# A change to a kernel

A Trainium2 kernel in raw Bass. Each change is traced through the code before it is run; then its result is given, and at the end why.

## The inputs

From the reference program:

~~~python
kernel_name = 'mk_early_fusion_d1_tok_img768_r4_c4f79b'
~~~

The reference program's inputs, by name, type and shape:

~~~text
x: float32 [4, 3, 96, 96]
txt: float32 [4, 512, 192]
L0_tok_curve: int32 [256, 2]
L0_tok_proj_w: float32 [192, 3]
L0_tok_proj_b: float32 [192]
L0_attn_Wq: float32 [192, 768]
L0_attn_Wk: float32 [192, 768]
L0_attn_Wv: float32 [192, 384]
L0_attn_Wg: float32 [192, 384]
L0_attn_Wo: float32 [384, 192]
L0_attn_gn_weight: float32 [384]
L0_attn_gn_bias: float32 [384]
L0_ffn_P: float32 [8, 192, 16]
L0_ffn_C: float32 [8, 64, 16]
L0_ffn_W1: float32 [8, 64, 16, 32]
L0_ffn_b1: float32 [8, 64, 32]
L0_ffn_W2: float32 [8, 64, 32, 16]
L0_ffn_b2: float32 [8, 64, 16]
L0_ffn_G1: float32 [128, 64]
L0_ffn_g1b: float32 [64]
L0_ffn_G2: float32 [64, 192]
L0_ffn_g2b: float32 [192]
~~~

## The kernel

This version passes the check below. Parts that the changes do not touch are left out, as marked.

~~~python
from contextlib import ExitStack
import concourse.bass as bass
from concourse import mybir
F32 = mybir.dt.float32
BF16 = mybir.dt.bfloat16
I32 = mybir.dt.int32
ALU = mybir.AluOpType
ACT = mybir.ActivationFunctionType
AXX = mybir.AxisListType.X
P = 128
B, CIN, IMG = 4, 3, 96
NPATCH, TXT, D = 256, 512, 192
# ... lines 13 to 15 left out
TILES = B * CH
PAIRS = TILES // 2
# ... lines 18 to 21 left out
S, R, M, TOPK, HID, GH = 8, 16, 64, 4, 32, 64
BLK = 512
NBLK = B * T // BLK
NIT = NBLK * 4
# ... lines 26 to 28 left out
GROUPS = NIT * 8
JBANK, PBANK, TBANK, WBANK, YBANK = 2, 3, 4, 5, 7
# ... lines 31 to 35 left out
def fused_layer(nc, t):
# ... lines 37 to 42 left out
    with ExitStack() as ctx:
# ... lines 44 to 50 left out
        ident = sb("ident", [P, P])
# ... lines 52 to 60 left out
        cblk = sb("cblk", [P, S * M])
# ... lines 62 to 77 left out
        with ExitStack() as region:
# ... lines 79 to 87 left out
            zp2 = alloc(region, "zp2", [P, 3, BLK], BF16)
# ... lines 89 to 140 left out
            xim = t1q[0:IMG, :, :, :].rearrange("p h a n -> p (h a n)")[:, 0:B * CIN * IMG]
            picked = pT[:, :, :, :].rearrange("p a h d -> p (a h d)")[:, 0:B * CIN * IMG]
        with ExitStack() as region:
            w1st = alloc(region, "w1st", [P, S, M * HID], BF16)
            ring = alloc(region, "ring", [P, RING, BLK])
            wbc = alloc(region, "wbc", [P, 4, 2, BLK])
            wT_odd = alloc(region, "wT_odd", [P, 4, BLK])
            w2cur = alloc(region, "w2cur", [P, 8, 4, 32])
            b2w = alloc(region, "b2w", [P, S, 32])
            sel = alloc(region, "sel", [P, 2, P], BF16)
            zq = (ring[:, 8:13, :].rearrange("p a n -> p (a n)").bitcast(BF16)[:, 0:9 * BLK]
                  .rearrange("p (b k n) -> p b k n", b=3, k=3))
        gap_x = ctx.enter_context(nc.sbuf_tensor("region_x", [P, 24352], F32))
        del gap_a, gap_b, gap_x
        ps = ctx.enter_context(nc.psum_tensor("ps", [P, 8 * 512], F32))
# ... lines 156 to 162 stand in the diff
                 "x2_d x2_t x2_e z_s z_e z_hi z_r z_mid z_lo b_hi b_r b_mid "
                 "w_stored r_stored zst_ld wst_ld spread0 spread1 spread2 spread3 w2_lo w2_hi s_full s_copied t_full wT_done "
                 "t_top t_mr p_dist e_done n_done p_em p_w hi_done r_done mid_done lo_done "
                 "duo_full duo_gelu duo_w duo_done two_full two_gelu two_done tri_full tri_gelu tri_done "
                 "second_done y_kept u_full u_done o_full "
                 "ready w1_lo fin_h stored").split()
        s = {n: sem(n) for n in names}
        lent = "t_mr p_dist p_w lo_done p_em n_done".split()
        def sums_before(k):
            return 2 * (k - k // CH)
        def flips(k):
            return k < CH - 1
        def attention_over(eng):
            eng.wait_ge(s["o_out"], TILES)
            eng.wait_ge(s["g_out"], TILES)
            eng.wait_ge(s["st_out"], sums_before(PAIRS))
        def gates_of(tile):
            blk, col = divmod(tile, 4)
            return (wT_odd if blk % 2 else wT_even)[:, :, col * P:col * P + P]
        def z_parts_of(blk):
            return zp2[:, :, :] if blk == 2 else zp[:, :, :]
        def dist_of(tile):
            return dist2[:, tile % 2, :] if tile >= LEAD else dist[:, :]
# ... lines 186 to 191 stand in the diff
        def outs(a, b, step=1):
            half = a // HALF
            return (oT_a, oT_b)[half][:, a - half * HALF:b - half * HALF:step, :, :]
        def gated(a, b):
            half = a // HALF
            return (gate_a, gate_b)[half][:, a - half * HALF:b - half * HALF, :, :]
        def place(g):
            i, n = divmod(g, 8)
            return i, n, i // 4, (i // 2) % 2, i % 2
        def load_w1(eng, a):
            lo = 4 * a
            what = "ld_scr1" if a else "ld_scr0"
            for n, k in enumerate((0, 1, 0, 2, 0, 1)):
                eng.dma_start(w1st[R * n:R * n + R, lo:lo + 4, :],
                              w1_parts[k, 4 * a * R:4 * a * R + 4 * R, :]
                              .rearrange("(s r) n -> r s n", r=R)).then_inc(s[what], 16)
            for k in range(3):
                eng.dma_start(w1st[96 + k:97 + k, lo:lo + 4, :],
                              b1_parts[k, 64 * a:64 * a + 64, :]
                              .rearrange("(o s a) n -> o s (a n)", o=1, s=4)).then_inc(s[what], 16)
        @block.sync
        def _(sp):
            sp.dma_start(xim.rearrange("p (n x) -> p n x", x=IMG),
                         t["x"].rearrange("b c y x -> y (b c) x")).then_inc(s["ld_img"], 16)
            sp.dma_start(curve_bc[:, :, :], _bcast(t["curve"], IMG)).then_inc(s["ld_row"], 16)
            sp.dma_start(iota_p[:, :], t["iota_p"]).then_inc(s["ld_row"], 16)
            sp.dma_start(curve_n[:, :, :], t["curve"].rearrange("(n p) c -> p n c", p=P)).then_inc(s["ld_col"], 16)
            sp.dma_start(iota_x[:, :], t["iota_x"]).then_inc(s["ld_col"], 16)
            sp.dma_start(ident[:, :], t["ident"]).then_inc(s["ld_wblk"], 16)
            sp.dma_start(wblk[:, :], t["wblk"]).then_inc(s["ld_wblk"], 16)
# ... lines 222 to 225 left out
            for b in range(B):
                first = 12 * (b // 2) + 4 + b % 2
                sp.dma_start(h[:, first:first + 7:2, :],
                             t["txt"][b].rearrange("(c p) e -> p c e", p=P)).then_inc(s["ld_text"], 16)
            load_wcat("ld_q", 0, QK)
            sp.dma_start(rope[:, 0:2, :, :], t["rope"][:, 0:2, :, :]).then_inc(s["ld_rope0"], 16)
            load_wcat("ld_k", QK, 2 * QK)
            sp.dma_start(vscale[:, :, :], t["vscale"]).then_inc(s["ld_small"], 16)
            sp.dma_start(causal[:, :], t["causal"]).then_inc(s["ld_small"], 16)
            sp.dma_start(halves[:, :], t["halves"]).then_inc(s["ld_small"], 16)
            load_wcat("ld_vg", 2 * QK, 2 * QK + 2 * HV)
            sp.dma_start(oscale[:, :, :, :], t["oscale"]).then_inc(s["ld_osc"], 16)
            sp.dma_start(rope[:, 2:CH, :, :], t["rope"][:, 2:CH, :, :]).then_inc(s["ld_rope1"], 16)
            for dst, src in ((gnw[:, :], t["gnw"]), (gnb[:, :], t["gnb"]),
                             (wo[:, :, :], t["wo"].rearrange("(c p) e -> p c e", p=P)),
                             (pw[:, 0, :], t["pw"][0:P, :]), (pw[0:D2, 1, :], t["pw"][P:D, :]),
                             (cblk[:, :], t["cblk"])):
                sp.dma_start(dst, src).then_inc(s["ld_mid"], 16)
            sp.dma_start(w1f[:, :], t["w1"]).then_inc(s["ld_w1"], 16)
            sp.dma_start(b1f[:, :], t["b1"]).then_inc(s["ld_w1"], 16)
            sp.dma_start(w_parts[:, :, :, :, :, 3, :].rearrange("a j t r m n -> (a j t r m) n").bitcast(F32),
                         t["zeros"].to_broadcast([S * M // 2, B * T // 2])).then_inc(s["zeroed"], 16)
            sp.wait_ge(s["w1_lo"], 1)
            for k in range(3):
                sp.dma_start(w1_parts[k], w1p[:, k, :]).then_inc(s["st_w1"], 16)
                sp.dma_start(b1_parts[k], b1p[:, k, :]).then_inc(s["st_w1"], 16)
            def store_z(blk):
                sp.wait_ge(s["z_lo"], blk + 1)
                sp.dma_start(z_parts[:, :, blk * BLK:blk * BLK + BLK].rearrange("k p n -> p k n"),
                             z_parts_of(blk)).then_inc(s["st_z"], 16)
            def store_rows(tile):
                sp.wait_ge(s["wT_done"], tile + 1)
                blk, col = divmod(tile, 4)
                for jj in range(2):
                    sp.dma_start(w_rows[:, :, blk, jj, col * P:col * P + P].rearrange("a m n -> m a n"),
                                 gates_of(tile)[M * jj:M * jj + M, 1:4:2, :]).then_inc(s["r_stored"], 16)
            def store_gates(tile):
                sp.wait_ge(s["lo_done"], LENT + tile + 1)
                for k in range(3):
                    sp.dma_start(w_parts[:, :, :, :, :, k, tile * P:tile * P + P].rearrange("g j t r m n -> (j t r m) g n"),
                                 wp_of(tile)[:, k, :, :]).then_inc(s["w_stored"], 16)
            def load_z(m):
# ... lines 268 to 270 left out
                if a == 0:
                    sp.wait_ge(s["st_z"], 16 * blk + 16)
# ... lines 273 to 276 left out
            def load_gates(i):
                _, _, blk, a, kt = place(8 * i)
                sp.wait_ge(s["w_stored"], 48 * min(TILES, 4 * blk + 4))
# ... lines 280 to 295 left out
                    sp.wait_ge(s["tri_done"], g - 3)
                m = 32 * kt + 4 * n
                sp.dma_start(wbc[:, g % 4, :, :].rearrange("p j n -> p (j n)"),
                             w_rows[a, m:m + 4, blk, :, :].rearrange("m j n -> m (j n)")
                             .rearrange("(o m) n -> o m n", o=1).to_broadcast([HID, 4, 2 * BLK])).then_inc(s[f"spread{g % 4}"], 16)
            def store_out(blk):
                sp.wait_ge(s["fin_h"], 2 * blk + 2)
                for x in range(2):
                    sp.dma_start(out[2 * (blk // 3) + x, (blk % 3) * 2 * P:(blk % 3) * 2 * P + 2 * P, :]
                                 .rearrange("(k p) e -> p k e", p=P),
                                 h[:, blk * 4 + x:blk * 4 + 4:2, :]).then_inc(s["stored"], 16)
            store_rows(0)
            store_gates(0)
            store_rows(1)
# ... lines 310 to 333 stand in the diff
            sp.wait_ge(s["st_z"], 16)
            load_z(0)
# ... lines 336 to 349 stand in the diff
                if n == 2 and i + 1 < NIT and (i + 1) % 4 != 0:
                    load_gates(i + 1)
                if n == 4 and i + 1 < NIT and (i + 1) % 4 == 0:
                    load_gates(i + 1)
                if n == 3 and i % 2 == 0 and i + 2 < NIT:
                    load_z(i // 2 + 1)
                if n == 5 and i % 4 == 1 and i > 1:
                    store_out(i // 4 - 1)
                if n in (1, 2) and i == 0:
                    store_z(n)
                if n >= 3 and i == 1:
                    dst, src = finals[n - 3]
                    sp.dma_start(dst, src).then_inc(s["ld_final"], 16)
                if n == 0 and i == 2:
                    sp.dma_start(g2b[:, :], t["g2"][GH:GH + 1, :].to_broadcast([P, D])).then_inc(s["ld_bias"], 16)
# ... lines 365 to 368 left out
                if i % 2 == 0 and n == 7 and tile < TILES:
                    store_rows(tile - 1)
                if i % 2 == 1 and tile <= TILES:
                    if n == 0:
                        store_gates(tile - 2)
                    if n == 1:
                        store_rows(tile - 1)
                    if n == 2:
                        store_gates(tile - 1)
# ... lines 378 to 380 left out
        def _(pe):
            def keep_warm(n, to):
                for _ in range(n):
                    pe.matmul(bank(to), vn[:, 0, 0:2, :].rearrange("p e v -> p (e v)"),
                              vn[:, :, :, :].rearrange("p a e v -> p (a e v)")[:, 0:512], start=True, stop=True)
            pe.wait_ge(s["fill_set"], 1)
            keep_warm(3, 7)
            pe.wait_ge(s["ld_img"], 16)
            pe.wait_ge(s["hot"], 1)
            for n in range(2):
# ... lines 391 to 393 left out
                mm.then_inc(s["seen"], 1)
            def turn_pix(n):
                pe.wait_ge(s["picked_s"], n + 1)
                pe.transpose(bank(6 + n, 0, P, 0, B * CIN + 1), pix[:, n, :], ident[:, :]).then_inc(s["pix_t"], 1)
            def image(n, k):
                pe.wait_ge(s["pixt_s"], n + 1)
                pe.matmul(bank(2 * n + k, 0, 384), pixT[:, n, :], wblk[:, 384 * k:384 * k + 384],
                          start=True, stop=True).then_inc(s["img"], 1)
            keep_warm(2, 7)
            pe.wait_ge(s["ld_wblk"], 16 * 2)
            turn_pix(0)
            image(0, 0)
            turn_pix(1)
            image(1, 0)
            image(0, 1)
            image(1, 1)
            keep_warm(2, 4)
            def xn_turn(k):
                pe.wait_ge(s["xn_d"], k + 1)
                for n in range(4):
                    mm = pe.transpose(bank(7, n * P, n * P + P), xn[:, n, :], ident[:, :])
                mm.then_inc(s["xn_t"], 1)
            def whole(to, k, x, col, n):
                for a in range(0, n, 512):
                    w = min(512, n - a)
                    pe.matmul(bank(to + a // 512, 0, w), xnT[:, k % 2, x, :], wcat[:, 0, col + a:col + a + w],
                              start=True, stop=False)
            def rest(to, step, k, col, n):
                for a in range(0, n, 512):
                    w = min(512, n - a)
                    for x in range(2):
                        mm = pe.matmul(bank(to + step * x + a // 512, 0, w), xnT[D2 * x:D2 * x + D2, k % 2, 2 + x, :],
# ... lines 426 to 447 left out
            def keys(k):
                if k == 0:
                    pe.wait_ge(s["ld_k"], 16 * 3)
# ... lines 451 to 457 left out
            def values(k):
                if k == 0:
                    pe.wait_ge(s["ld_vg"], 16 * 3)
# ... lines 461 to 478 left out
            def turn(k, x):
# ... lines 480 to 487 left out
                for e in range(H):
                    col = 4 * 512 + (x * H + e) * P
                    mm = pe.transpose(ps[:, col:col + P], t1k[:, x, e, :], ident[:, :])
# ... lines 491 to 507 left out
            def turn_state(k):
                pe.wait_ge(s["st_out"], 2 * k + 2)
                pe.wait_ge(s["xn_e"], k + 3)
                for x in range(2):
                    v = state[:, 0, x, :, :].rearrange("p h v -> p (h v)")
                    for g in range(VP):
                        mm = pe.transpose(bank(7 - x, g * P, g * P + P), v[:, g * P:g * P + P], ident[:, :])
# ... lines 515 to 525 left out
            def outputs(k, x):
                pe.wait_ge(s["m"], 2 * k + x + 1)
                if k % CH:
                    pe.wait_ge(s["st_out"], sums_before(k))
                if 0 < k < CH:
                    pe.wait_ge(s["flip_s"], 2 * k)
                for g in range(VP):
                    for part in range(2 if k % CH else 1):
                        for e in range(2):
                            o = bank(4 + x, g * P, g * P + P, e * DV, e * DV + DV)
                            if part == 0:
                                mm = pe.matmul(o, vn[:, x, 2 * g + e, :], pT[:, x, 2 * g + e, :], start=True,
                                               stop=(k % CH == 0))
                            else:
                                mm = pe.matmul(o, state[:, 1 if k < CH else k % 2, x, 2 * g + e, :], qT[:, (2 * g + e) // 3, (2 * g + e) % 3 * 2 + x, :],
                                               start=False, stop=True)
                mm.then_inc(s["at_full"], 1)
            def gn_mean(bb, to):
                pe.wait_ge(s["ld_small"], 16 * 3)
                pe.wait_ge(s["gn_in"], bb + 1)
                pe.matmul(bank(to, 0, 12), halves[:, :], gmv[:, 2 * bb:2 * bb + 2, :, :].rearrange("p b g k -> p (b g k)"),
                          start=True, stop=True).then_inc(s["gn_m"], 1)
            def gn_spread(bb, to):
                pe.wait_ge(s["gn_dev"], bb + 1)
                pe.matmul(bank(to, 0, 6), halves[:, :], gtmp[:, 1, :, :].rearrange("p b g -> p (b g)"),
                          start=True, stop=True).then_inc(s["gn_v"], 1)
            def wo_pair(k, to):
                if k >= PAIRS // 2:
                    pe.wait_ge(s["yg_t"], k - PAIRS // 2 + 1)
                elif k % 2:
                    pe.wait_ge(s["yg_o"], k // 2 + 1)
                else:
                    pe.wait_ge(s["yg_e"], k // 2 + 1)
                v = outs(2 * k, 2 * k + 2)
                for x in range(2):
                    for g in range(VP):
                        mm = pe.matmul(bank(to, x * D, x * D + D), v[:, x, g, :], wo[:, g, :], start=(g == 0),
                                       stop=(g == VP - 1))
                mm.then_inc(s["wo_s"], 1)
            def turn_x2(k, to):
                pe.wait_ge(s["x2_d"], k + 1)
                for x in range(2):
                    n = 2 * (k % 2) + x
                    pe.transpose(bank(to, x * P, x * P + P), x2[:, n, 0:P], ident[:, :])
                    mm = pe.transpose(bank(to, 256 + x * P, 256 + x * P + P, 0, D2), x2[:, n, P:D], ident[:, :])
                mm.then_inc(s["x2_t"], 1)
            def project_z(blk, to):
                pe.wait_ge(s["x2_e"], 2 * blk + 2)
                pe.matmul(bank(to), pw[:, 0, :], x2T[:, 0, :], start=True, stop=False)
                pe.matmul(bank(to), pw[0:D2, 1, :], x2T[0:D2, 1, :], start=False, stop=True).then_inc(s["z_s"], 1)
            def scores(tile, to):
                mm = pe.matmul(bank(to), zT[:, tile * P:tile * P + P], cblk[:, :], start=True, stop=True)
                mm.then_inc(s["s_full"], 1)
            def turn_gates(tile, to):
                pe.wait_ge(s["p_w"], LENT + tile + 1)
                for g in range(4):
                    mm = pe.transpose(bank(to, g * P, g * P + P),
                                      wn[:, 2 * g:2 * g + 2, :].rearrange("p s m -> p (s m)"), ident[:, :])
                mm.then_inc(s["t_full"], 1)
            xn_turn(0)
            pe.wait_ge(s["image"], 4)
            pe.wait_ge(s["ld_q"], 16 * 3)
            for k in range(PAIRS):
# ... lines 589 to 594 left out
                if k == 11:
                    pe.wait_ge(s["res"], 5)
                    turn_gates(1, 7)
# ... lines 598 to 609 left out
                if k == 11:
                    pe.wait_ge(s["wT_done"], 2)
# ... lines 612 to 619 left out
                if k == 7:
                    gn_spread(0, 7)
                if k == 8:
                    pe.wait_ge(s["ld_mid"], 16 * 6)
                    wo_pair(0, 7)
                if k == 9:
                    project_z(0, 7)
                if k == 10:
                    pe.wait_ge(s["s_copied"], 2)
                    wo_pair(3, 7)
                if k == 11:
                    pe.wait_ge(s["s_copied"], 3)
                    wo_pair(5, 7)
                if last:
# ... lines 634 to 636 left out
                    outputs(p, 0)
                    outputs(p, 1)
                if k == 8:
                    pe.wait_ge(s["res"], 1)
                    wo_pair(1, 7)
# ... lines 642 to 644 left out
                if k == 10:
                    pe.wait_ge(s["res"], 4)
                    turn_gates(0, 7)
                values(k)
                if k + 1 < PAIRS:
                    if k == 7:
                        pe.wait_ge(s["gn_var"], 1)
                    if k == 8:
                        pe.wait_ge(s["res"], 2)
                    if k == 9:
                        pe.wait_ge(s["s_copied"], 1)
                    if k == 10:
                        pe.wait_ge(s["wT_done"], 1)
                    xn_turn(k + 1)
                gates(k)
                if k == 9:
                    pe.wait_ge(s["xn_e"], 11)
                    wo_pair(2, 7)
                if k == 10:
                    pe.wait_ge(s["xn_e"], 12)
                    wo_pair(4, 7)
# ... lines 666 to 674 stand in the diff
            turn_gates(2, 1)
            pe.wait_ge(s["res"], 6)
# ... lines 677 to 698 stand in the diff
            scores(LEAD, PBANK)
            pe.wait_ge(s["wT_done"], 4)
            wo_pair(9, 1)
            pe.wait_ge(s["res"], 7)
            wo_pair(10, 4)
            pe.wait_ge(s["res"], 8)
            wo_pair(11, 5)
# ... lines 706 to 712 stand in the diff
                to = (0, 1, JBANK, TBANK)[j]
                col = kt * (32 * HID) + n * P
                return pe.matmul(bank(to), w1st[0:99, 4 * a + j, col:col + P], zst[0:99, (i // 2) % 2, j, :],
                                 start=True, stop=True)
            def duo_firsts(g):
                if g % 16 == 0:
# ... lines 719 to 724 stand in the diff
                first(g, 1).then_inc(s["duo_full"], 1)
            def tri_first(g):
                if g > 0:
                    pe.wait_ge(s["tri_gelu"], g)
                else:
                    pe.wait_ge(s["res"], PAIRS - 1)
                first(g, 3).then_inc(s["tri_full"], 1)
            def two_first(g):
                if g > 0:
                    pe.wait_ge(s["two_done"], g)
                first(g, 2).then_inc(s["two_full"], 1)
            def duo_gates(g):
                i, n, blk, a, kt = place(g)
                if n == 0:
                    pe.wait_ge(s["wst_ld"], 48 * (i + 1))
                if g > 0:
                    pe.wait_ge(s["duo_done"], g)
                else:
                    pe.wait_ge(s["res"], PAIRS)
# ... lines 744 to 748 left out
            def second(g):
# ... lines 750 to 754 left out
                if n == 0 and kt == 0:
                    pe.wait_ge(s["wT_done"], 4 * blk + 4)
# ... lines 757 to 770 left out
            def first_final(blk, to):
                if blk == 0:
                    pe.wait_ge(s["ld_final"], 16 * 5)
                pe.wait_ge(s["y_kept"], 2 * blk + 2)
                for a in range(2):
                    for half in range(2):
                        mm = pe.matmul(bank(to, 0, 2 * P, GH * half, GH * half + GH), g1[:, a, :],
# ... lines 778 to 780 left out
            def second_final(blk, half, to):
# ... lines 782 to 784 left out
                for n in range(2):
                    mm = pe.matmul(bank(to, n * D, n * D + D), uT[GH * half:GH * half + GH, n * P:n * P + P],
# ... lines 787 to 792 left out
            for g in range(GROUPS):
                i, n = divmod(g, 8)
                tile = i + LEAD
                if i in (4, 8, 12):
                    later = i // 4 + 2
                    if n == 0:
                        pe.wait_ge(s["wT_done"], tile - 1)
                        pe.wait_ge(s["s_copied"], tile + 1)
                        turn_x2(2 * later, PBANK)
                    if n == 1:
                        pe.wait_ge(s["x2_e"], 2 * later + 1)
                        turn_x2(2 * later + 1, PBANK)
                    if n == 2:
                        project_z(later, PBANK)
                    if n == 4:
                        pe.wait_ge(s["z_e"], later + 1)
                if n == 4 and tile + 1 < TILES:
# ... lines 810 to 815 stand in the diff
                    tri_first(g + 1)
                if i % 2 == 0 and tile < TILES:
                    if n == 5:
                        pe.wait_ge(s["s_copied"], min(TILES, tile + 2))
                        turn_gates(tile - 1, PBANK)
                    if n == 7:
                        pe.wait_ge(s["wT_done"], tile)
                        turn_gates(tile, PBANK)
                if g >= 2 and g % 16 != 2:
                    second(g - 2)
                if i % 4 == 1 and i > 1:
                    if n == 0:
                        pe.wait_ge(s["wT_done"], min(TILES, tile))
                        first_final(i // 4 - 1, PBANK)
                    if n == 2:
                        second_final(i // 4 - 1, 0, PBANK)
                    if n == 3:
                        second_final(i // 4 - 1, 1, PBANK)
                if g + 1 < GROUPS:
# ... lines 835 to 838 left out
            second(GROUPS - 2)
            second(GROUPS - 1)
            first_final(NBLK - 1, PBANK)
            pe.wait_ge(s["duo_done"], GROUPS)
# ... lines 843 to 845 left out
        def _(act):
            act.wait_ge(s["fill_set"], 1)
            act.activation(act_carrier[:, :], act_carrier[:, :], ACT.Sqrt)
            def pix_out(n):
                act.wait_ge(s["pix_t"], n + 1)
                act.copy(pixT[:, n, :], bank(6 + n, 0, P, 0, B * CIN + 1)).then_inc(s["pixt_s"], 1)
            def image_out(m, n, k):
                act.wait_ge(s["img"], m)
                act.copy(h[:, 12 * k + 2 * n:12 * k + 2 * n + 2, :],
                         bank(2 * n + k, 0, 384).rearrange("p (b e) -> p b e", b=2)).then_inc(s["image"], 1)
# ... lines 856 to 905 left out
                for x in range(2):
                    tile = 2 * k + x
                    mm = act.activation(x2[:, 2 * (k % 2) + x, :], h[:, tile, :], ACT.Identity,
                                        bias=shift[:, tile:tile + 1], scale=rstd[:, tile:tile + 1])
                mm.then_inc(s["x2_d"], 1)
            def x2_out(k, at):
                act.wait_ge(s["x2_t"], k + 1)
                if k > 1:
                    act.wait_ge(s["z_s"], k // 2)
                col = (k % 2) * 2 * P
                act.copy(x2T[:, 0, col:col + 2 * P], bank(at, 0, 2 * P))
                act.copy(x2T[0:D2, 1, col:col + 2 * P], bank(at, 2 * P, 4 * P, 0, D2)).then_inc(s["x2_e"], 1)
            def z_out(blk, at):
                act.wait_ge(s["z_s"], blk + 1)
# ... lines 920 to 925 stand in the diff
            def z_mid(blk):
                act.wait_ge(s["z_r"], blk + 1)
                act.copy(z_parts_of(blk)[:, 1, :], zr[:, :]).then_inc(s["z_mid"], 1)
            def copy_scores(tile, at):
                act.wait_ge(s["s_full"], tile + 1)
                act.wait_ge(s["t_mr"], LENT + tile)
                act.wait_ge(s["p_dist"], LENT + tile)
                act.copy(sc[:, :, 0:M], bank(at).rearrange("p (s m) -> p s m", m=M)).then_inc(s["s_copied"], 1)
            def exps(tile):
                act.wait_ge(s["p_dist"], LENT + tile + 1)
                act.activation(dist[:, :], dist[:, :], ACT.Exp).then_inc(s["e_done"], 1)
            def pair_exps(tile):
                act.wait_ge(s["p_dist"], LENT + tile + 1)
                if tile == LEAD:
# ... lines 940 to 943 left out
            def keep_gates(tile, at):
                act.wait_ge(s["t_full"], tile + 1)
                if tile >= 8:
                    act.wait_ge(s["r_stored"], 32 * (tile - 7))
                    act.wait_ge(s["lo_done"], LENT + tile - 7)
                act.copy(gates_of(tile), bank(at).rearrange("p (g n) -> p g n", g=4)).then_inc(s["wT_done"], 1)
# ... lines 950 to 952 left out
            act.activation(act_carrier[:, :], ident[:, 0:1], ACT.Silu)
            for k in range(PAIRS):
# ... lines 955 to 963 left out
                if k == 11:
                    keep_gates(1, 7)
# ... lines 966 to 969 left out
                if k == 1:
                    act.wait_ge(s["ld_w1"], 32)
# ... lines 972 to 987 left out
                if k == 10:
# ... lines 989 to 991 left out
                    keep_gates(0, 7)
# ... lines 993 to 997 left out
                if k + 1 < PAIRS:
                    xn_out(k + 1)
                if k == 6:
                    act.wait_ge(s["st_w1"], 96)
                for x in range(2):
                    act.wait_ge(s["g_full"], k + 1)
                    act.activation(gated(2 * k + x, 2 * k + x + 1).rearrange("p o g n -> p (o g n)"), bank(2 + x, 0, 384),
                                   ACT.Silu).then_inc(s["g_out"], 1)
                if k == 8:
                    ln_root(3, 0, 4)
            keep(PAIRS - 1, 0)
            copy_scores(3, 0)
            keep(PAIRS - 1, 1)
            exps(3)
            ln_root(4, 4, 12)
# ... lines 1013 to 1021 stand in the diff
            z_out(1, 7)
            x2_out(4, 2)
            x2_out(5, 3)
            normed(1, 1)
            copy_scores(4, 0)
            z_out(2, 7)
            z_high(1)
            z_high(2)
            act.activation(act_carrier[:, :], ident[:, 0:1], ACT.Gelu_apprx_tanh)
            z_mid(1)
            copy_scores(LEAD, PBANK)
            z_mid(2)
            def keep_y(m):
                act.wait_ge(s["second_done"], 16 * m + 16)
# ... lines 1036 to 1038 left out
            def final_gelu(blk, at):
                act.wait_ge(s["u_full"], blk + 1)
                if blk == 0:
                    act.wait_ge(s["ld_final"], 16 * 5)
# ... lines 1043 to 1046 left out
            for g in range(GROUPS):
# ... lines 1048 to 1053 left out
                if i % 2 == 0 and n == 6 and tile < TILES:
                    keep_gates(tile - 1, PBANK)
                if i % 2 == 1 and n == 0 and tile <= TILES:
                    keep_gates(tile - 1, PBANK)
# ... lines 1058 to 1063 left out
                if i in (4, 8, 12):
                    later = i // 4 + 2
                    if n == 0:
                        x2_out(2 * later, PBANK)
                    if n == 1:
                        x2_out(2 * later + 1, PBANK)
                    if n == 2:
                        z_out(later, PBANK)
# ... lines 1072 to 1074 left out
                if n == 1 and i % 4 == 1 and i > 1:
                    final_gelu(i // 4 - 1, PBANK)
# ... lines 1077 to 1080 left out
                if n == 4 and tile + 1 < TILES:
                    copy_scores(tile + 1, PBANK)
            keep_y(2 * NBLK - 1)
            final_gelu(NBLK - 1, PBANK)
        @block.vector
        def _(dve):
# ... lines 1087 to 1092 left out
            dve.wait_ge(s["ld_row"], 16 * 2)
            dve.tensor_scalar(row_hot[:, :], curve_bc[:, :, 1], iota_p[0:IMG, 0:1], None, ALU.is_equal).then_inc(s["hot"], 1)
            dve.wait_ge(s["ld_col"], 16 * 2)
# ... lines 1096 to 1099 left out
            for n in range(2):
                dve.wait_ge(s["seen"], n + 1)
# ... lines 1102 to 1105 left out
                dve.tensor_reduce(pix[:, n, 0:B * CIN], picked.rearrange("p (n x) -> p n x", x=IMG), AXX,
                                  ALU.add).then_inc(s["picked_s"], 1)
                dve.wait_ge(s["picked_s"], n + 1)
# ... lines 1109 to 1112 left out
            dve.wait_ge(s["ld_text"], 64)
            tile_stats(texts[0:6])
            dve.wait_ge(s["image"], 2)
            tile_stats(range(4))
            def variances(a, b):
                st = stats[:, a:b, :]
                l0, l1, l2 = lns[:, 0, a:b], lns[:, 1, a:b], lns[:, 2, a:b]
                link(dve.tensor_tensor(l0, st[:, :, 1], st[:, :, 4], ALU.add))
                link(dve.tensor_scalar(mean[:, a:b], l0, 0.5, None, ALU.mult))
                link(dve.tensor_tensor(l1, st[:, :, 1], st[:, :, 4], ALU.subtract))
                link(dve.tensor_tensor(l0, l1, l1, ALU.mult))
                link(dve.tensor_tensor(l1, st[:, :, 2], st[:, :, 5], ALU.add))
                link(dve.tensor_scalar(l1, l1, 1.0 / D, EPS, ALU.mult, ALU.add))
                dve.scalar_tensor_tensor(l2, l0, 0.25, l1, ALU.mult, ALU.add).then_inc(s["ln_var"], 1)
# ... lines 1127 to 1129 left out
            def shifts(n, a, b):
                inverses(n, a, b)
                dve.scalar_tensor_tensor(shift[:, a:b], mean[:, a:b], -1.0, rstd[:, a:b], ALU.mult,
                                         ALU.mult).then_inc(s["ln_done"], 1)
            dve.wait_ge(s["st1"], 10)
            variances(0, 4)
# ... lines 1136 to 1147 left out
            dve.wait_ge(s["image"], 4)
# ... lines 1149 to 1151 left out
            variances(4, TILES)
            inverses(2, 4, TILES)
            dve.wait_ge(s["ld_rope0"], 16)
            def rotate_queries(k, x):
# ... lines 1156 to 1160 left out
                if k == 2 and x == 1:
                    dve.wait_ge(s["ld_rope1"], 16)
# ... lines 1163 to 1178 left out
            def values(k, x):
                dve.wait_ge(s["v_full"], k + 1)
                if k == 0:
                    dve.wait_ge(s["ld_small"], 16 * 3)
# ... lines 1183 to 1219 left out
            def mask(k, x):
                dve.wait_ge(s["sc"], 2 * k + 2)
                if k > 0:
                    dve.wait_ge(s["at_full"], 2 * (k - 1) + x + 1)
                col = 4 * 512 + x * QK
                dve.tensor_tensor(pT[:, x, :, :], ps[:, col:col + QK].rearrange("p (h n) -> p h n", n=P),
                                  _mid(causal[:, :], H), ALU.mult).then_inc(s["m"], 1)
            def outputs(k, x):
                dve.wait_ge(s["at_full"], 2 * k + x + 1)
                if k == 0:
                    dve.wait_ge(s["ld_osc"], 16)
                dve.tensor_tensor(outs(2 * k + x, 2 * k + x + 1).rearrange("p o g n -> p (o g n)"), bank(4 + x, 0, HV),
                                  oscale[:, k % CH, :, :].rearrange("p g n -> p (g n)"), ALU.mult).then_inc(s["o_out"], 1)
# ... lines 1233 to 1256 left out
            def gn_scale(bb):
                dve.wait_ge(s["gn_std"], bb + 1)
                dve.wait_ge(s["ld_mid"], 16 * 6)
# ... lines 1260 to 1264 left out
            def gate_mul(k):
# ... lines 1266 to 1271 left out
                if k < PAIRS // 2:
# ... lines 1273 to 1288 left out
            def row_stats(k):
                dve.wait_ge(s["res"], k + 1)
                dve.bn_stats(stats[:, 2 * k, :], h[:, 2 * k, :])
                dve.bn_stats(stats[:, 2 * k + 1, :], h[:, 2 * k + 1, :]).then_inc(s["st2"], 1)
# ... lines 1293 to 1338 left out
            for k in range(PAIRS):
                p = k - 1
                last = p >= 0
                if k + 1 < PAIRS:
                    xn_make(k + 1)
                if k == 9:
                    shifts(3, 0, 4)
# ... lines 1346 to 1352 left out
                if last:
                    mask(p, 0)
                    mask(p, 1)
# ... lines 1356 to 1386 left out
                if last:
                    outputs(p, 0)
                    if p % CH < CH - 1:
                        add_sums(p, 0)
                    outputs(p, 1)
# ... lines 1392 to 1397 left out
                if k == 6:
                    dve.wait_ge(s["st_w1"], 96)
# ... lines 1400 to 1402 left out
                if k == 6:
                    gn_aggr(0)
                if k == 7:
                    gn_scale(0)
                if k == 8:
                    row_stats(0)
                    row_stats(1)
                    dve.wait_ge(s["st2"], 2)
                    variances(0, 4)
                if k == 9:
                    dve.wait_ge(s["wo_s"], 2)
                    dve.memset(sc[:, :, M:M + 4], FILLER)
                    largest(0, 0, S)
                if k == 11:
# ... lines 1417 to 1432 stand in the diff
            gn_aggr(1)
            gn_dev(1, 6)
            gn_var(1, 6)
            gn_scale(1)
            normed(6, 6)
            gate_mul(6)
            normed(7, 8)
            gate_mul(7)
            gate_mul(8)
            largest(4, 0, S)
            gate_mul(9)
            mark(4, 0, S)
            residual(6, 4)
            gate_mul(10)
# ... lines 1447 to 1459 left out
            for g in range(GROUPS):
# ... lines 1461 to 1475 left out
                if i % 4 == 1 and i > 1 and n in (2, 3):
                    finish(i // 4 - 1, n - 2, PBANK)
# ... lines 1478 to 1480 left out
                if i == 2 and n == 3:
                    row_stats(10)
                    row_stats(11)
                    dve.wait_ge(s["st2"], PAIRS)
                    variances(12, 24)
                if i == 2 and n == 4:
                    shifts(5, 12, 24)
# ... lines 1488 to 1501 left out
        def _(pool):
            pool.memset(act_carrier[:, :], 1.0)
            pool.memset(vn[:, :, :, :], 0.0).then_inc(s["fill_set"], 1)
# ... lines 1505 to 1516 left out
            def swapped_queries(k, x):
                pool.wait_ge(s["sq"], 2 * k + x + 1)
                if k == 0 and x == 0:
                    pool.wait_ge(s["ld_rope0"], 16)
                if k == 2 and x == 0:
                    pool.wait_ge(s["ld_rope1"], 16)
# ... lines 1523 to 1545 left out
                pool.tensor_tensor(z_parts_of(blk)[:, 2, :], zr[:, :], z_parts_of(blk)[:, 1, :], ALU.subtract).then_inc(s["z_lo"], 1)
            def distances(tile):
                pool.wait_ge(s["p_em"], LENT + before(tile))
                pool.wait_ge(s["n_done"], LENT + before(tile) * 2)
                pool.wait_ge(s["t_top"], tile * 2 + 2)
                pool.wait_ge(s["s_copied"], tile + 1)
                pool.tensor_tensor(dist_of(tile)[:, 0:S * M].rearrange("p (s m) -> p s m", m=M), sc[:, :, 0:M],
                                   _last(top8[:, :, 0], M), ALU.subtract)
                pool.tensor_tensor(dist_of(tile)[:, S * M:].rearrange("p (s k) -> p s k", k=TOPK), top8[:, :, 0:TOPK],
                                   _last(top8[:, :, 0], TOPK), ALU.subtract).then_inc(s["p_dist"], 1)
            def weights(tile):
                pool.wait_ge(s["p_em"], LENT + tile + 1)
                pool.wait_ge(s["n_done"], LENT + tile * 2 + 2)
                if tile > 0:
                    pool.wait_ge(s["t_full"], tile)
# ... lines 1561 to 1567 stand in the diff
                pool.tensor_tensor(wr[:, :, :], gates_of(tile)[:, 0:4:2, :], wp_of(tile)[:, 0, :, :], ALU.subtract).then_inc(s["r_done"], 1)
            def low_parts(tile):
                pool.wait_ge(s["r_done"], tile + 1)
                pool.tensor_copy(wp_of(tile)[:, 1, :, :], wr[:, :, :]).then_inc(s["mid_done"], 1)
                pool.wait_ge(s["mid_done"], tile + 1)
                pool.tensor_tensor(wp_of(tile)[:, 2, :, :], wr[:, :, :], wp_of(tile)[:, 1, :, :], ALU.subtract).then_inc(s["lo_done"], 1)
            def x2_make(k, x):
                pool.wait_ge(s["ln_done"], 3)
                pool.wait_ge(s["x2_t"], k - 1)
                tile = 2 * k + x
                ins = pool.tensor_scalar(x2[:, 2 * (k % 2) + x, :], h[:, tile, :], mean[:, tile:tile + 1],
                                         rstd[:, tile:tile + 1], ALU.subtract, ALU.mult)
                if x == 1:
                    ins.then_inc(s["x2_d"], 1)
            def add_bias(blk, half):
# ... lines 1583 to 1585 left out
            for k in range(PAIRS):
# ... lines 1587 to 1646 left out
            for g in range(GROUPS):
# ... lines 1648 to 1655 left out
                if i == 4 and n == 0:
                    pool.wait_ge(s["ld_bias"], 16)
# ... lines 1658 to 1686 left out
def constants():
# ... lines 1688 to 1708 left out
    halves = np.kron(np.eye(2), np.ones((DV, DV))) / DV
    f = np.float32
    return {"rope": rope.astype(f), "oscale": osc.astype(f), "vscale": vsc.astype(f),
            "causal": np.triu(np.ones((P, P))).astype(f), "ident": np.eye(P, dtype=f),
            "sel": sel.reshape(P, 2 * P).view(f), "halves": halves.astype(f),
            "zeros": np.zeros((1, B * T // 2), f), "iota_p": np.arange(P, dtype=f)[:, None], "iota_x": np.tile(np.arange(IMG, dtype=f), (P, 1)),
            "ones": np.full((3, 2048), 0x3F803F80, dtype=np.uint32).view(f)}
def layouts(i):
# ... lines 1717 to 1723 left out
    cblk = np.zeros((S, R, S, M), f)
    for k in range(S):
        cblk[k, :, k, :] = g["L0_ffn_C"][k].T
# ... lines 1727 to 1743 left out
    return {
# ... lines 1745 to 1748 left out
        "pw": g["L0_ffn_P"].transpose(1, 0, 2).reshape(D, S * R), "cblk": cblk.reshape(P, S * M),
# ... lines 1750 to 1767 left out
~~~

## The check

Each version is built for the chip and then run in the instruction-level simulator with its race detector on. The run must end, and the outputs must be finite and agree with the reference within bounds. A version can fail by a data race, a semaphore race, a deadlock, NaN or inf, wrong values, a read of memory that it has not written, or a refusal by the build. The simulator fills memory that was never written with NaN and refuses most reads of bytes that still belong to an earlier tile. The race detector takes semaphore waits and drains, with what follows from them, as order. Queue order serves between TensorE's matmuls and transposes, except in the row-tile case below; on another engine it does not order a compute instruction's write after an earlier compute instruction's read, whatever the distance. It also counts as data races, when nothing orders them, two engines on one PSUM bank and 32-partition quadrant, reads included; two matmuls from different row tiles of one tiling mode into one bank and quadrant; and two Pool instructions in which different Q7 cores both read or both write the same 16 partitions, the cores being counted from each operand's start partition. A wait on an engine's compute instruction covers its earlier compute instructions. Most reads of SBUF or PSUM bytes last written under another tensor's name are refused, padding included.

## Change 1, to the kernel above

~~~diff
--- before.py
+++ after.py
@@ -156,7 +156,7 @@
         def bank(n, a=0, b=512, p0=0, p1=P):
             return ps[p0:p1, n * 512 + a:n * 512 + b]
         block = ctx.enter_context(nc.Block())
-        names = ("zeroed ld_img ld_text ld_row ld_col ld_wblk ld_q ld_k ld_vg ld_rope0 ld_rope1 ld_small ld_osc fill_set ld_mid ld_late ld_final ld_bias ld_sel ld_w1 ld_scr0 ld_scr1 st_w1 st_z hot seen picked_s pix_t pixt_s img image "
+        names = ("zeroed ld_img ld_text ld_row ld_col ld_wblk ld_q ld_k ld_vg ld_rope0 ld_rope1 ld_small ld_osc fill_set ld_mid ld_late ld_ones ld_final ld_bias ld_sel ld_w1 ld_scr0 ld_scr1 st_w1 st_z hot seen picked_s pix_t pixt_s img image "
                  "st1 st2 ln_var ln_std ln_done xn_d xn_t xn_e "
                  "q_full k_full v_full g_full rq rk sq mq aq ak v_out g_out turned kept sc m st_full st_out flipped flip_s at_full o_out dchain "
                  "gn_in gn_m gn_dev gn_v gn_var gn_std gn_done yn yn_dve h_b yg_e yg_o yg_t wo_s res "
@@ -186,6 +186,8 @@
         def mr_of(tile):
             return mr2[:, tile % 2, :, :] if tile >= LEAD else mr[:, :, :]
         def wp_of(tile):
+            if tile == 3:
+                return zp2[:, :, 0:2 * P].rearrange("p k (a n) -> p k a n", a=2)
             return wp2[:, tile % 2, :, :, :] if tile >= LEAD else wp[:, :, :, :]
         def before(tile):
             return tile - 1 if tile >= LEAD else tile
@@ -310,24 +312,24 @@
             store_gates(1)
             def load_ones(m):
                 sp.dma_start(zst[96:99, m, :, :].rearrange("p b n -> p (b n)").bitcast(F32),
-                             t["ones"][:, 1024 * m:1024 * m + 1024]).then_inc(s["ld_late"], 16)
+                             t["ones"][:, 1024 * m:1024 * m + 1024]).then_inc(s["ld_ones" if m else "ld_late"], 16)
             store_z(0)
             sp.wait_ge(s["st_w1"], 96)
             sp.wait_ge(s["g_full"], PAIRS)
             load_w1(sp, 0)
             store_rows(2)
-            store_rows(3)
-            store_gates(2)
-            store_gates(3)
             sp.wait_ge(s["aq"], TILES)
             sp.wait_ge(s["ak"], TILES)
             attention_over(sp)
             sp.wait_ge(s["wo_s"], PAIRS // 2)
             sp.dma_start(sel[:, :, :].rearrange("p q n -> p (q n)").bitcast(F32), t["sel"]).then_inc(s["ld_sel"], 16)
+            store_rows(3)
+            store_gates(2)
+            store_gates(3)
             sp.dma_start(b2w[:, :, :], t["b2"]).then_inc(s["ld_late"], 16)
             load_w2(0, 0)
             load_w2(0, 1)
-            for g in range(3):
+            for g in range(4):
                 spread(g)
             sp.wait_ge(s["yg_t"], 2)
             load_ones(0)
@@ -336,14 +338,14 @@
             sp.wait_ge(s["yg_t"], 4)
             sp.wait_ge(s["zeroed"], 16)
             load_gates(0)
+            load_w1(sp, 1)
             load_ones(1)
-            load_w1(sp, 1)
             finals = ((g1[:, :, :], t["g1"]), (g1b[0:GH, 0:1], t["g1b"]), (g1b[GH:P, 0:1], t["g1b"]),
                       (g2[0:GH, :], t["g2"][0:GH, :]), (g2[GH:P, :], t["g2"][0:GH, :]))
             for g in range(GROUPS):
                 i, n = divmod(g, 8)
                 tile = i + LEAD
-                if g + 3 < GROUPS:
+                if 0 < g < GROUPS - 3:
                     spread(g + 3)
                 if n == 1 and i > 0:
                     load_w2(i, 1)
@@ -666,9 +668,9 @@
             turn(PAIRS - 1, 0)
             pe.wait_ge(s["v_out"], TILES)
             scores(3, 0)
-            def keep_clock(n):
+            def keep_clock(n, to=7):
                 for _ in range(n):
-                    pe.matmul(bank(7), ident[:, :], cblk[:, :], start=True, stop=True)
+                    pe.matmul(bank(to), ident[:, :], cblk[:, :], start=True, stop=True)
             turn(PAIRS - 1, 1)
             heads(PAIRS - 1, 0)
             heads(PAIRS - 1, 1)
@@ -677,22 +679,22 @@
             keep_clock(1)
             outputs(PAIRS - 1, 0)
             outputs(PAIRS - 1, 1)
-            pe.wait_ge(s["wT_done"], 3)
-            turn_gates(3, 1)
             pe.wait_ge(s["g_out"], TILES)
             turn_x2(2, 2)
             turn_x2(3, 3)
+            pe.wait_ge(s["wT_done"], 3)
+            turn_gates(3, 1)
             keep_clock(1)
             gn_mean(1, 6)
+            gn_spread(1, 6)
             project_z(1, 7)
             turn_x2(4, 2)
-            gn_spread(1, 6)
             turn_x2(5, 3)
             pe.wait_ge(s["z_e"], 2)
             pe.wait_ge(s["s_copied"], 4)
             scores(4, 0)
+            wo_pair(6, 4)
             project_z(2, 7)
-            wo_pair(6, 4)
             wo_pair(7, 5)
             wo_pair(8, 2)
             pe.wait_ge(s["z_e"], 3)
@@ -706,7 +708,7 @@
             pe.wait_ge(s["s_copied"], 5)
             pe.wait_ge(s["res"], 10)
             pe.wait_ge(s["ld_sel"], 16)
-            pe.wait_ge(s["ld_late"], 16 * 3)
+            pe.wait_ge(s["ld_late"], 16 * 2)
             pe.wait_ge(s["ld_scr0"], 16 * 9)
             def first(g, j):
                 i, n, blk, a, kt = place(g)
@@ -719,6 +721,7 @@
                     pe.wait_ge(s["zst_ld"], 96 * (g // 16 + 1))
                 if g == 16:
                     pe.wait_ge(s["ld_scr1"], 16 * 9)
+                    pe.wait_ge(s["ld_ones"], 16)
                 if g > 0:
                     pe.wait_ge(s["duo_gelu"], g)
                 first(g, 0)
@@ -810,6 +813,8 @@
                     pe.wait_ge(s["wT_done"], tile if i % 2 else tile - 1)
                     if i > 4:
                         pe.wait_ge(s["fin_h"], 2 * ((i - 1) // 4))
+                    if i == 2:
+                        keep_clock(1, PBANK)
                     scores(tile + 1, PBANK)
                 if g + 1 < GROUPS:
                     duo_firsts(g + 1)
@@ -920,6 +925,8 @@
                 act.copy(zT[:, blk * BLK:blk * BLK + BLK], bank(at)).then_inc(s["z_e"], 1)
             def z_high(blk):
                 act.wait_ge(s["z_e"], blk + 1)
+                if blk == 2:
+                    act.wait_ge(s["w_stored"], 48 * 4)
                 if blk > 0:
                     act.wait_ge(s["st_z"], 16 * (blk - 1 if blk in (2, 3) else blk))
                 act.copy(z_parts_of(blk)[:, 0, :], zT[:, blk * BLK:blk * BLK + BLK]).then_inc(s["z_hi"], 1)
@@ -1013,9 +1020,9 @@
             keep_gates(2, 1)
             x2_make(2, 2)
             x2_make(3, 2)
-            keep_gates(3, 1)
             x2_out(2, 2)
             x2_out(3, 3)
+            keep_gates(3, 1)
             x2_make(4, 2)
             x2_make(5, 2)
             gn_root(1)
@@ -1417,16 +1424,16 @@
                     chosen_exps(2)
                     normaliser(2)
                     row_stats(5)
-                    dve.wait_ge(s["st2"], 6)
-                    variances(4, 12)
             largest(3, 0, S)
             mark(3, 0, S)
+            dve.wait_ge(s["st2"], 6)
+            variances(4, 12)
+            mask(PAIRS - 1, 0)
+            mask(PAIRS - 1, 1)
+            shifts(4, 4, 12)
             chosen_exps(3)
-            mask(PAIRS - 1, 0)
-            shifts(4, 4, 12)
-            mask(PAIRS - 1, 1)
+            outputs(PAIRS - 1, 0)
             normaliser(3)
-            outputs(PAIRS - 1, 0)
             group_stats(PAIRS - 1, 0)
             outputs(PAIRS - 1, 1)
             group_stats(PAIRS - 1, 1)
@@ -1561,7 +1568,7 @@
                 pool.tensor_tensor(wn[:, :, :], mr_of(tile)[:, :, 0:M], _last(norm[:, tile % 2, 1, :], M), ALU.mult).then_inc(s["p_w"], 1)
             def high_part(tile):
                 pool.wait_ge(s["wT_done"], tile + 1)
-                if tile > 0:
+                if tile > 0 and tile != 3:
                     pool.wait_ge(s["w_stored"], 48 * before(tile))
                 pool.tensor_copy(wp_of(tile)[:, 0, :, :], gates_of(tile)[:, 0:4:2, :]).then_inc(s["hi_done"], 1)
                 pool.wait_ge(s["hi_done"], tile + 1)
~~~

### Trace

1. The diff, hunk by hunk.
 - New semaphore `ld_ones`.
 - `wp_of(3)` becomes `zp2[:, :, 0:256]`.
 - `load_ones(1)` signals `ld_ones`.
 - SP: `store_rows(3)`, `store_gates(2)` and `store_gates(3)` move behind the `sel` load. `spread(3)` moves before the loop. `load_w1(sp, 1)` goes ahead of `load_ones(1)`. The loop's spread guard changes.
 - PE: `keep_clock` takes a bank, and `turn_gates(3, 1)`, `gn_spread(1, 6)` and `wo_pair(6, 4)` move. The `ld_late` wait falls to 32, an `ld_ones` wait is added at g=16, and a warm-up matmul goes into PBANK at i=2.
 - ACT: `z_high(2)` waits for `w_stored` 192, and `keep_gates(3, 1)` follows two `x2_out`.
 - DVE: `variances(4, 12)`, `shifts`, `chosen_exps(3)` and `normaliser(3)` are reordered.
 - Pool: `high_part(3)` loses its `w_stored` wait.

2. Shape of `wp_of(3)`. `zp2` is [P, 3, 512] BF16. The slice gives [P, 3, 256], and the rearrange gives [P, 3, 2, 128]. The source `gates_of(tile)[:, 0:4:2, :]` is [P, 2, 128], so they match. `high_part` and `low_parts` write all three parts before `store_gates(3)` reads them, behind `lo_done` LENT+4, all under the name `zp2`.

3. Does dropping the `w_stored` 144 wait lose an order for `wp`? Tile 3 no longer writes `wp`. Its next writer is tile 4, where `before(4)` is 4, so it waits for 192, which includes tile 2's and tile 3's stores. Tile 5 also waits for 192.

4. The dropped wait also ordered the Pool write of `wr` for tile 3 behind `low_parts(2)`'s read of `wr`. Is that pair bare now? `high_part` still has `pool.wait_ge(s["hi_done"], tile + 1)` before the `wr` write. `hi_done` 4 comes from the tile 3 copy, issued after `low_parts(2)`, and a wait on an engine's compute instruction covers its earlier compute instructions. The order remains.

5. Can DMA counts mix? Tile 2 and tile 3 stores may now be in flight together on `w_stored`. The Trainium skill warns that an intermediate value then proves nothing. The only wait for 144 was the removed one. `load_gates(0)`, `high_part(4)` and `z_high(2)` wait for 192, the whole of four tiles. Tile 4's stores need `lo_done` LENT+5, behind `high_part(4)`'s own wait for 192, so they cannot fill that count early.

6. `zp2` reuse. `z_high(2)` overwrites part 0 after `w_stored` 192, when tile 3's stores have landed. `z_mid(2)` follows on the same ACT queue behind that wait, and the Pool write of part 2 subtracts part 1, so it follows `z_mid`. Both later writers are covered.

7. Can the new ACT wait close a cycle? `z_high(2)` needs `store_gates(3)`, which needs `lo_done` LENT+4 and the waits that the move puts before it on SP: `aq`, `ak`, `attention_over`, `wo_s` 6. All of these come from the attention phase or from `wo_pair(0..5)`. `high_part(3)` needs `wT_done` 4, which `keep_gates(3, 1)` gives earlier on ACT. A cycle would need Pool to put block 1's `z_lo` before `low_parts(3)`, as `z_mid(1)` follows `z_high(2)`. The Pool sequence is left out, so this stays open. No printed line forms the cycle.

8. `zp2` is now written earlier than `z_high(2)`. Do its bytes belong to someone else then? It sits in another region list than `t1q` and `pT`. Before the change it lived until `store_z(2)` at g=2, after `w1st`, `sel`, `b2w` and `wbc` slots 0 to 3 were loaded, so it cannot share bytes with those. The allocator is left out, and no printed line shows a conflict.

9. SP moves. `sel` still follows `attention_over` and `wo_s` 6. It loses the tile 2 and tile 3 store waits, and whether its bytes needed them is not printed. `spread(3)` uses `wbc[:, 3]`, a first use. In the loop g=1 issues `spread(4)` and g=GROUPS-4 issues `spread(GROUPS-1)`, so each group has exactly one. `store_rows(3)` still precedes `spread(0)` on SP. Which earlier tenant held `wbc` slot 3 is left out.

10. `ld_late` now gets b2w and `load_ones(0)`: 2 × 16 = 32, matching PE's wait. `zst[96:99, 1]` is first read when (i//2)%2 = 1, at i=2, g=16. There `duo_firsts(16)` waits for `ld_ones` 16 before `first(16, 0)`, and the printed `tri_first(g + 1)` follows it on PE. The bytes are covered.

11. PE `turn_gates(3, 1)` now follows `turn_x2(2, 2)` and `turn_x2(3, 3)`. ACT now runs `keep_gates(2)`, `x2_make(2)`, `x2_make(3)`, `x2_out(2)`, `x2_out(3)`, `keep_gates(3)`: the same order. Bank 1 is rewritten after `wT_done` 3, and `wo_pair(9, 1)` waits for `wT_done` 4.

12. `gn_spread(1, 6)` overwrites bank 6 after `gn_dev` 2, so DVE has read the mean. It delays `project_z(1, 7)`, but DVE's road to `gn_dev(1)` needs only attention outputs, and ACT's `x2_make(5)` needs `x2_t` 4, already signalled. `turn_x2(4, 2)` still follows `project_z(1)`'s `x2_e` 4, so bank 2 has been read.

13. `wo_pair(6, 4)` before `project_z(2, 7)`: it waits for `yg_t` 1. On ACT `gn_root(1)` and `normed(1, 1)` precede `z_out(2, 7)`, so neither needs the delayed projection. `scores(4, 0)` stays ahead of it for DVE's later `largest(4)`. `wo_pair(8, 2)` still follows `project_z(2)`'s `x2_e` 6.

14. DVE: `variances(4, 12)` keeps its `st2` 6 wait and now follows `mark(3)`. ACT's `exps(3)` needs `p_dist`, which needs `largest(3)`, already before it. ACT's `ln_root(4)` then feeds `shifts`. `normaliser(3)` after `outputs(11, 0)` needs `at_full` 23. PE reaches that through `turn_gates(2, 1)`, which needs only tile 2's weights, and `turn_gates(3)` comes later on PE. There is no cycle. `mask(11, 1)` reads columns 2816 to 3583, banks 5 and 6, while PE's first outputs use bank 4.

15. The `keep_clock(1, PBANK)` at i=2, n=4 writes bank 3 directly before `scores(8, PBANK)` on the same queue, behind the same `wT_done` 6 wait. The Trainium skill states that matmuls complete in program order, and `scores` starts afresh with `start=True`. `ident` and `cblk` are loaded fp32 tensors of legal shape.

16. Weighing. No certain fault appears. The open points are the unseen Pool order in step 7 and the unseen byte tenants in steps 8 and 9. The riskiest new access is the use of `zp2` for tile 3, closed by `act.wait_ge(s["w_stored"], 48 * 4)` before `z_high(2)` overwrites it. The forecast is a pass.

Verdict before the run: it passes the check (chance of passing: 78 in 100).

### Result

The version passed the check.

## Why change 1 passed

A near version failed with a semaphore race:

~~~text
SemaphoreRace: PE (I-3123) waits for semaphore $115 ld_late >= 32, which can be met by SP (I-142) (incremented it to 16), SP (I-154) (incremented it to 32) and also by SP (I-154) (incremented it to 32), SP (I-178) (incremented it to 48): on hardware the wait may pass after either.
~~~

From that version to this one:

~~~diff
--- before.py
+++ after.py
@@ -157,5 +157,5 @@
             return ps[p0:p1, n * 512 + a:n * 512 + b]
         block = ctx.enter_context(nc.Block())
-        names = ("zeroed ld_img ld_text ld_row ld_col ld_wblk ld_q ld_k ld_vg ld_rope0 ld_rope1 ld_small ld_osc fill_set ld_mid ld_late ld_final ld_bias ld_sel ld_w1 ld_scr0 ld_scr1 st_w1 st_z hot seen picked_s pix_t pixt_s img image "
+        names = ("zeroed ld_img ld_text ld_row ld_col ld_wblk ld_q ld_k ld_vg ld_rope0 ld_rope1 ld_small ld_osc fill_set ld_mid ld_late ld_ones ld_final ld_bias ld_sel ld_w1 ld_scr0 ld_scr1 st_w1 st_z hot seen picked_s pix_t pixt_s img image "
                  "st1 st2 ln_var ln_std ln_done xn_d xn_t xn_e "
                  "q_full k_full v_full g_full rq rk sq mq aq ak v_out g_out turned kept sc m st_full st_out flipped flip_s at_full o_out dchain "
@@ -313,5 +313,5 @@
             def load_ones(m):
                 sp.dma_start(zst[96:99, m, :, :].rearrange("p b n -> p (b n)").bitcast(F32),
-                             t["ones"][:, 1024 * m:1024 * m + 1024]).then_inc(s["ld_late"], 16)
+                             t["ones"][:, 1024 * m:1024 * m + 1024]).then_inc(s["ld_ones" if m else "ld_late"], 16)
             store_z(0)
             sp.wait_ge(s["st_w1"], 96)
@@ -722,5 +722,5 @@
                 if g == 16:
                     pe.wait_ge(s["ld_scr1"], 16 * 9)
-                    pe.wait_ge(s["ld_late"], 16 * 3)
+                    pe.wait_ge(s["ld_ones"], 16)
                 if g > 0:
                     pe.wait_ge(s["duo_gelu"], g)
~~~

The weak place is PE's lowered `pe.wait_ge(s["ld_late"], 16 * 2)`. It must prove that `b2w` and `load_ones(0)` have landed. Here only those two transfers raise `ld_late`, so 32 is its final value and no other increments can give it. The line that keeps this is `.then_inc(s["ld_ones" if m else "ld_late"], 16)`: `load_ones(1)` counts on `ld_ones`, for which PE waits separately at g=16, before `first(16, 0)` reads that slice of `zst`.

In the near version `load_ones(1)` also raised `ld_late`, to 48, and nothing between made SP wait for 32. The message says that 32 can be met by I-142 and I-154, or by I-154 and I-178. In issue order these are likely `b2w`, `load_ones(0)` and `load_ones(1)`. The wait could then pass with `b2w` still in flight.

The rule is in the message, and the DMA skill page agrees: two DMAs in flight on one semaphore let a later one's completions fill an earlier one's count. The kernel before the change was protected by waiting for all three, `16 * 3`. Tile 3's gate parts in `zp2` are held by `act.wait_ge(s["w_stored"], 48 * 4)` before `z_high(2)` overwrites them.

On a chip. No chip run of this version is shown, and a pass in the simulator leaves that open.

The trace in hindsight. Step 12 overstates one point. It says that DVE's road to `gn_dev(1)` needs only attention outputs, but the DVE queue also puts `shifts(4, 4, 12)`, `chosen_exps(3)` and `normaliser(3)` before it, and step 14 itself feeds `shifts` from ACT's `ln_root(4)`. The conclusion stands, because ACT issues `exps(3)` and `ln_root(4)` before `z_out(1, 7)`. Step 10 decided it: `ld_late` gets two increments, 2 × 16 = 32, and `ld_ones` gets one. It recounted the sum and the g=16 wait, but did not say that a third increment left on `ld_late` would make 32 ambiguous; step 5 applied that very rule only to `w_stored`. The closing step named `zp2` as the riskiest access, while the near version failed on `ld_late`. Step 4 took the Pool order of `low_parts(2)` and `high_part(3)` from left-out lines. Steps 7, 8 and 9 left open the Pool sequence, the byte tenants of `zp2` and `wbc` slot 3, and the tenants of `sel`; the pass settles these for the checker.

To carry over. When a change lowers a wait on a semaphore that several DMAs raise, count every increment that can be in flight at that wait: the value must need all of them, or each one that it does not need must be ordered after the wait or after the increments that the wait counts, or be given its own semaphore.
